# A change to a kernel

A Trainium2 kernel in Tile for eight cores. Each change is traced through the code before it is run; then its result is given, and at the end why.

## The inputs

From the reference program:

~~~python
kernel_name = 'mk_conv_attn_hybrid_d2_conv_nhwc128_r2_903b48'
~~~

The reference program's inputs, by name, type and shape, before any split over the cores:

~~~text
x: bfloat16 [16, 32, 32, 64]
L0_conv_gn_scale: bfloat16 [64]
L0_conv_gn_bias: bfloat16 [64]
L0_conv_wq: bfloat16 [64, 64]
L0_conv_bq: bfloat16 [64]
L0_conv_wk: bfloat16 [64, 64]
L0_conv_bk: bfloat16 [64]
L0_conv_wv: bfloat16 [64, 64]
L0_conv_bv: bfloat16 [64]
L0_conv_wo: bfloat16 [64, 64]
L0_conv_bo: bfloat16 [64]
L1_attn_Wq: bfloat16 [64, 64]
L1_attn_Wk: bfloat16 [64, 64]
L1_attn_Wv: bfloat16 [64, 64]
L1_ffn_gate_w: bfloat16 [32, 64]
L1_ffn_gate_b: bfloat16 [32]
L1_ffn_weight1: bfloat16 [32, 65, 256]
L1_ffn_weight2: bfloat16 [32, 257, 64]
~~~

## The kernel

This version passes the check below.

~~~python
import heapq
import numpy as np
import ml_dtypes
from contextlib import ExitStack
from concourse import mybir, bass
from concourse.libnrt import PhysicalAddress, get_dma_mask_from_physical, logical_to_physical_core_id
A = mybir.AluOpType
F = mybir.ActivationFunctionType
E = mybir.EngineType
AX = mybir.AxisListType.X
BF = mybir.dt.bfloat16
F32 = mybir.dt.float32
I32 = mybir.dt.int32
BIG = 1e30
LATER = 3000.0
FIRST = 30000.0
POST = ("ggga", "ggga", "xxxa", "vvva", "ggga", "xgga", "xdxa", "smvb")
def input_shard_spec():
    return {"x": (("core_a", "core_b", "hbm"), None, None, None)}
def constants():
    i, k = np.arange(128)[:, None], np.arange(128)[None, :]
    parts = [
        ("ident", np.eye(128)),
        ("grp", np.where(i // 4 == k // 4, 1.0 / 4096, 0.0)),
        ("trim", np.where(i <= k, 0.0, -BIG)),
        ("ones", np.ones((128, 128))),
        ("fold", np.where(i % 64 == np.arange(64)[None, :], 1.0, 0.0)),
        ("par", np.where(i // 64 == np.arange(32)[None, :] % 2, 1.0, 0.0)),
        ("fold32", np.where(i % 32 == np.arange(32)[None, :], 1.0, 0.0)),
        ("cen", np.concatenate([np.eye(128, 64) - 1.0 / 64, np.full((128, 1), 1.0 / 64)], axis=1)),
    ]
    at, rng = 0, {}
    for n, a in parts:
        rng[n] = (at, at + a.shape[1])
        at += a.shape[1]
    return np.concatenate([a for _, a in parts], axis=1).astype(ml_dtypes.bfloat16), rng
class Root:
    def __init__(self, shape, make, tag=None, bufs=0, psum=False, at=0.0):
        self.shape, self.make, self.tag, self.bufs, self.psum, self.at = shape, make, tag, bufs, psum, at
        self.tile, self.log, self.left, self.free = None, [], 0, 0.0
        self.log_ops, self.open, self.f32, self.by = set(), False, False, None
    def __getitem__(self, idx):
        return Ref(self, idx if isinstance(idx, tuple) else (idx,))
    def get(self):
        if self.tile is None:
            self.tile = self.make()
        return self.tile
class Ref:
    def __init__(self, root, idx, chain=()):
        self.root, self.idx, self.chain = root, idx, chain
        box, size = [], 1
        for d, n in enumerate(root.shape):
            i = idx[d] if d < len(idx) else slice(None)
            r = range(n)[i] if isinstance(i, slice) else range(i, i + 1)
            box.append((min(r), max(r) + 1))
            size *= len(r) if d else 1
        self.box, self.size = ([(0, n) for n in root.shape] if root.psum else box), size
    def _with(self, *c):
        return Ref(self.root, self.idx, self.chain + (c,))
    def __getitem__(self, idx):
        return self._with("__getitem__", (idx,), {})
    def __getattr__(self, name):
        if name not in ("rearrange", "unsqueeze", "to_broadcast", "bitcast"):
            raise AttributeError(name)
        return lambda *a, **k: self._with(name, a, k)
    def get(self):
        x = self.root.get()[self.idx]
        for name, a, k in self.chain:
            x = getattr(x, name)(*a, **k)
        return x
class Op:
    def __lt__(self, other):
        return self.n < other.n
    def __init__(self, n, engs, method, args, kw):
        self.n, self.engs, self.method, self.args, self.kw = n, engs, method, args, kw
        self.deps, self.users, self.roots = {}, [], []
class Plan:
    LAT = {("PE", "PE"): 0.0, ("DVE", "DVE"): 127.0, ("ACT", "ACT"): 143.0, ("POOL", "POOL"): 100.0, ("POOL", "DVE"): 80.0, ("ACT", "DVE"): 142.0}
    WARM, warm = 230.0, None
    def __init__(self, engines):
        self.engines, self.ops, self.direct, self.clock, self.tags, self.boost, self.phase = engines, [], False, {}, {}, 0.0, 0
    def __getattr__(self, name):
        raise AttributeError(name)
    def engine(self, name):
        plan = self
        class Proxy:
            def __getattr__(self, method):
                return lambda *a, **k: plan.call(name, method, a, k)
        return Proxy()
    def cost(self, eng, method, writes, reads, kw):
        n = max([r.size for r in writes + reads])
        out = writes[0]
        if eng == "PE":
            cols = (kw_or(reads, 1).size if method == "matmul" else 128)
            f32 = reads[0].root.f32
            return max(27.0, cols / 1.94) * (4 if f32 else 1) + (100 if f32 else 0)
        if eng == "ACT":
            ptr = sum(isinstance(kw.get(k), Ref) for k in ("bias", "scale", "accum_out"))
            return 52 + 0.833 * n + 93 * ptr + (42 if n < 8 else 0)
        if eng == "DVE":
            if method == "bn_stats":
                return 135.0
            if method == "bn_aggr":
                return 75.0
            if method == "memset":
                return 10 + n * (0.26 if not out.root.f32 else 0.52)
            half = not out.root.f32 and all(not r.root.f32 for r in reads) and method in ("tensor_copy", "tensor_tensor")
            if method == "scalar_tensor_tensor" or (method == "tensor_scalar" and isinstance(kw.get("scalar2"), Ref)):
                return 60 + 1.29 * out.size
            m = out.size if method in ("tensor_copy", "tensor_tensor", "tensor_scalar", "memset") else n
            return 64 + m * (0.52 if half else 1.05)
        if method == "memset":
            return 30 + n * 0.9
        if kw.get("op") == A.pow:
            return 983.0
        if method == "tensor_copy":
            return 60 + 1.1 * n
        return 80 + 2.3 * out.size
    def call(self, eng, method, args, kw):
        engs = eng.split("|")
        if self.direct:
            return self.emit("DVE" if engs[0] == "POOL" else engs[0], method, args, kw)
        op = Op(len(self.ops), engs, method, args, kw)
        pos = [a for a in args if isinstance(a, Ref)]
        named = {k: x for k, x in kw.items() if isinstance(x, Ref)}
        writes = [named[k] for k in ("out", "accum_out") if k in named]
        if not writes:
            writes, pos = pos[:1], pos[1:]
        reads = pos + [x for k, x in named.items() if k not in ("out", "accum_out")]
        op.durs = {e: 1283.0 if method == "preload_act_table_set" else self.cost(e, method, writes, reads, kw) for e in engs}
        op.at, op.boost, op.crit, op.phase = 0.0, self.boost, False, self.phase
        for refs, wr in ((reads, False), (writes, True)):
            for r in refs:
                root = r.root
                op.at = max(op.at, root.at)
                if op not in root.log_ops:
                    root.log_ops.add(op)
                    root.left += 1
                    op.roots.append(root)
                for other, box, w in root.log:
                    if other is not op and (w or wr) and all(a < d and c < b for (a, b), (c, d) in zip(box, r.box)):
                        self.dep(op, other)
        for refs, wr in ((reads, False), (writes, True)):
            for r in refs:
                r.root.log.append((op, r.box, wr))
        self.ops.append(op)
        return op
    def emit(self, eng, method, args, kw):
        f = lambda x: x.get() if isinstance(x, Ref) else x
        if eng == "ACT" and method == "tensor_copy":
            method = "copy"
        return getattr(self.engines[eng], method)(*[f(a) for a in args], **{k: f(x) for k, x in kw.items()})
    def dep(self, op, other, lat=None):
        if other not in op.deps:
            other.users.append(op)
            op.deps[other] = lat
    def lat(self, a, b):
        return self.LAT.get((a, b), 195.0 if a == "PE" else 180.0)
    def start(self, op, e):
        start = max([self.clock.get(e, 0.0), op.at] + [d.end + (self.lat(d.eng, e) if l is None else l) for d, l in op.deps.items()])
        for root in op.roots:
            if root.psum and root.by not in (None, e):
                start = max(start, root.free + self.lat(root.by, e))
            if root.tag and not root.open:
                used = self.tags.setdefault(root.tag, [])
                if root.tag == "psum_m" and any(d not in root.log_ops and not hasattr(d, "end") for o in root.log_ops if o.engs == ["PE"] for d in o.deps):
                    return None
                if len(used) >= root.bufs:
                    old = used[-root.bufs]
                    if old.left:
                        return None
                    start = max(start, old.free + 60.0)
        return start
    def issue(self, phase):
        busy = self.clock
        for op in reversed(self.ops):
            op.level = min(op.durs.values()) + max([150.0 + u.level if op.deps is not None and u.deps[op] is None else u.deps[op] + u.level
                                                    for u in op.users if hasattr(u, "level")], default=0.0)
        ops = [op for op in self.ops if op.phase == phase]
        waiting = {op: sum(not hasattr(d, "end") for d in op.deps) for op in ops}
        ready = {e: [op for op in ops if e in op.engs and waiting[op] == 0] for e in self.engines}
        exps = sum(op.crit for op in ops)
        left = len(ops)
        while left:
            best = None
            for e, lst in ready.items():
                cand = [(st, -op.level - op.boost, op) for op in lst for st in (self.start(op, e),) if st is not None]
                if not cand:
                    continue
                first, _, lead = min(cand)
                slack = max(40.0, min(160.0, 0.3 * lead.durs[e]))
                start, _, op = min((c for c in cand if c[0] <= first + slack), key=lambda c: c[1:])
                if best is None or start < best[0]:
                    best = (start, op, e)
            if best is None:
                raise RuntimeError("no instruction can start")
            start, op, e = best
            if len(op.engs) > 1:
                def finish(e2):
                    st = self.start(op, e2)
                    queue = sum(o.durs[e2] for o in ready[e2] if o is not op and o.level + o.boost > op.level + op.boost and len(o.engs) == 1)
                    return st + op.durs[e2] + 1.0 * queue
                e = min(op.engs, key=finish)
                start = self.start(op, e)
            op.eng = e
            if e == "PE" and self.warm:
                for _ in range(int((start - busy.get(e, 400.0) - 60.0) // self.WARM)):
                    self.warm()
            op.end = start + op.durs[e]
            busy[e] = op.end
            exps -= op.crit
            for root in op.roots:
                if root.tag and not root.open:
                    root.open = True
                    self.tags.setdefault(root.tag, []).append(root)
                root.left -= 1
                root.free, root.by = max(root.free, op.end), e
            for e2 in op.engs:
                ready[e2].remove(op)
            for u in op.users:
                if u in waiting:
                    waiting[u] -= 1
                    if waiting[u] == 0:
                        for e2 in u.engs:
                            ready[e2].append(u)
            self.emit(e, op.method, op.args, op.kw)
            left -= 1
        self.ops = [op for op in self.ops if op.phase != phase]
def kw_or(reads, i):
    return reads[i] if len(reads) > i else reads[-1]
def kernel(tc, ins, outs):
    nc = tc.nc
    plan = Plan({"DVE": nc.vector, "ACT": nc.scalar, "POOL": nc.gpsimd, "PE": nc.tensor})
    v, s, g, t, vg, va, vga = [plan.engine(n) for n in ("DVE", "ACT", "POOL", "PE", "DVE|POOL", "DVE|ACT", "DVE|POOL|ACT")]
    x = ins["x"].rearrange("b h w c -> b (h w) c")
    out = outs[0].rearrange("b h w c -> b (h w) c")
    cnp, crng = constants()
    ncst = cnp.shape[1]
    c_dram = nc.inline_tensor(cnp, name="consts")
    with ExitStack() as ctx:
        cp = ctx.enter_context(tc.sbuf_pool(name="consts", bufs=1))
        wp = ctx.enter_context(tc.sbuf_pool(name="work", bufs=1))
        pp = ctx.enter_context(tc.sbuf_pool(name="probs", bufs=12))
        ps_s = ctx.enter_context(tc.psum_pool(name="ps_s", bufs=3))
        ps_w = ctx.enter_context(tc.psum_pool(name="ps_w", bufs=1))
        ps_o = ctx.enter_context(tc.psum_pool(name="ps_o", bufs=2))
        ps_m = ctx.enter_context(tc.psum_pool(name="ps_m", bufs=2))
        dp = ctx.enter_context(tc.tile_pool(name="dr", bufs=1, space=bass.MemoryType.DRAM))
        def root(shape, dt, make, **k):
            r = Root(shape, make, **k)
            r.f32 = dt == F32
            return r
        def sb(shape, dt, name, at=0.0):
            tile = cp.tile(shape, dt, name=name)
            return root(shape, dt, lambda: tile, at=at)
        def work(shape, dt, name, bufs=2):
            return root(shape, dt, lambda: wp.tile(shape, dt, name=name, tag=name, bufs=bufs), tag=name, bufs=bufs)
        def psum(tag, shape, dt, name):
            pool = {"s": ps_s, "o": ps_o, "m": ps_m}[tag]
            return root(shape, dt, lambda: pool.tile(shape, dt, name=name, tag=tag), tag="psum_" + tag, bufs=3 if tag == "s" else 2, psum=True)
        order = ctx.enter_context(ExitStack())
        order.enter_context(tc.manual_schedule())
        nc.scalar.preload_act_table_set("natural_log_exp_and_others")
        zeros = cp.tile([128, 256], BF, name="zeros")
        idle = ps_w.tile([128, 256], F32, name="idle")
        nc.vector.memset(zeros[:], 0.0)
        plan.warm = lambda: nc.tensor.matmul(idle[:], zeros[:, 0:128], zeros[:], start=True, stop=True)
        xt = sb([128, 8, 130], BF, "xt", at=4400.0)
        cst = sb([128, 256], BF, "cst", at=4900.0)
        cst2 = sb([128, ncst - 256], BF, "cst2", at=6300.0)
        wqkv = sb([64, 3, 64], BF, "wqkv", at=5200.0)
        wo = sb([128, 64], BF, "wo", at=5700.0)
        vecs = sb([128, 4], BF, "vecs", at=5400.0)
        bo2 = sb([128, 64], BF, "bo2", at=6500.0)
        w1 = sb([64, 3, 64], BF, "w1", at=13500.0)
        gw = sb([32, 64], BF, "gw", at=13500.0)
        fw1 = sb([128, 16, 256], BF, "fw1", at=14000.0)
        fw2 = sb([128, 2, 32, 64], BF, "fw2", at=19500.0)
        fb1 = sb([32, 256], BF, "fb1", at=15500.0)
        fb2 = sb([32, 2, 64], BF, "fb2", at=15500.0)
        nc.sync.dma_start(out=xt[:, :, 0:64].get(), in_=x[0].rearrange("(j p) c -> p j c", p=128))
        nc.scalar.dma_start(out=cst[:].get(), in_=c_dram[:, 0:256])
        nc.sync.dma_start(out=xt[:, :, 64:128].get(), in_=x[1].rearrange("(j p) c -> p j c", p=128))
        nc.scalar.dma_start(out=wqkv[:, 0].get(), in_=ins["L0_conv_wq"][:, :])
        nc.scalar.dma_start(out=wqkv[:, 1].get(), in_=ins["L0_conv_wk"][:, :])
        for i, n in enumerate(("L0_conv_gn_scale", "L0_conv_gn_bias")):
            nc.gpsimd.dma_start(out=vecs[:, i:i + 1].get(), in_=ins[n].rearrange("(o c) -> o c", o=1).to_broadcast([2, 64]))
        for i, n in enumerate(("L0_conv_bq", "L0_conv_bv")):
            nc.gpsimd.dma_start(out=vecs[:, 2 + i:3 + i].get(), in_=ins[n].rearrange("(o c) -> o c", o=1).to_broadcast([2, 64]))
        nc.sync.dma_start(out=wqkv[:, 2].get(), in_=ins["L0_conv_wv"][:, :])
        for h in range(2):
            nc.sync.dma_start(out=wo[64 * h:64 * h + 64].get(), in_=ins["L0_conv_wo"][:, :])
        nc.vector.memset(bo2[:].get(), 0.0)
        for h in range(2):
            nc.scalar.dma_start(out=bo2[64 * h:64 * h + 1].get(), in_=ins["L0_conv_bo"].rearrange("(o c) -> o c", o=1))
        nc.sync.dma_start(out=cst2[:].get(), in_=c_dram[:, 256:])
        for i, n in enumerate(("L1_attn_Wq", "L1_attn_Wk", "L1_attn_Wv")):
            nc.sync.dma_start(out=w1[:, i].get(), in_=ins[n][:, :])
        nc.sync.dma_start(out=gw[:].get(), in_=ins["L1_ffn_gate_w"][:, :])
        fwin = ins["L1_ffn_weight1"].rearrange("(a two) d h -> two d a h", two=2)
        nc.sync.dma_start(out=fb1[:].get(), in_=ins["L1_ffn_weight1"][:, 64, :])
        nc.sync.dma_start(out=fb2[:].get(), in_=ins["L1_ffn_weight2"][:, 256:257, :].to_broadcast([32, 2, 64]))
        for h in range(2):
            nc.sync.dma_start(out=fw1[64 * h:64 * h + 64].get(), in_=fwin[h, 0:64])
        for h in range(2):
            nc.sync.dma_start(out=fw2[:, h].get(), in_=ins["L1_ffn_weight2"][:, 128 * h:128 * h + 128, :].rearrange("e d o -> d e o"))
        def cc_(n):
            a, b = crng[n]
            return cst[:, a:b] if b <= 256 else cst2[:, a - 256:b - 256]
        ident, grp, trim, ones = cc_("ident"), cc_("grp"), cc_("trim"), cc_("ones")
        fold, par, fold32, cen = cc_("fold"), cc_("par"), cc_("fold32"), cc_("cen")
        v.memset(xt[:, :, 128:129], 1.0)
        eps6, eps5 = sb([128, 1], F32, "eps6"), sb([128, 1], F32, "eps5")
        v.memset(eps6[:], 1e-6)
        v.memset(eps5[:], 1e-5)
        gbd, wbd = sb([128, 128], BF, "gbd"), sb([128, 128], BF, "wbd")
        v.memset(gbd[:], 0.0)
        v.memset(wbd[:], 0.0)
        U = sb([128, 1024], BF, "U")
        xT = [sb([128, 1024], BF, f"xT{b}") for b in range(2)]
        for b in range(2):
            v.memset(xT[b][64 * (1 - b):64 * (1 - b) + 64, :], 0.0)
        V0 = [sb([128, 8, 65], BF, f"V0{b}") for b in range(2)]
        T1 = [sb([128, 1024], BF, f"T1{b}") for b in range(2)]
        U1 = [sb([128, 1024], BF, f"U1{b}") for b in range(2)]
        V1 = [sb([128, 8, 66], BF, f"V1{b}") for b in range(2)]
        T2 = [sb([128, 1024], BF, f"T2{b}") for b in range(2)]
        y1 = [sb([128, 8, 64], F32, f"y1{b}") for b in range(2)]
        yc1 = [sb([128, 8, 64], F32, f"yc1{b}") for b in range(2)]
        ag1 = [sb([128, 8, 2], F32, f"ag1{b}") for b in range(2)]
        yc2 = [sb([128, 8, 64], F32, f"yc2{b}") for b in range(2)]
        y2 = [sb([128, 8, 64], F32, f"y2{b}") for b in range(2)]
        y2h = [sb([128, 2, 4, 64], BF, f"y2h{b}") for b in range(2)]
        tn1 = [sb([128, 8, 128], BF, f"tn1{b}") for b in range(2)]
        tn2 = [sb([128, 8, 2, 64], BF, f"tn2{b}") for b in range(2)]
        fin = [sb([128, 8, 64], BF, f"fin{b}") for b in range(2)]
        rls = sb([128, 8, 4], F32, "rls")
        m1, w1vT, gT4 = sb([128, 128], BF, "m1"), sb([128, 65], BF, "w1vT"), sb([128, 4, 128], BF, "gT4")
        for b in range(2):
            g.memset(V0[b][:, :, 64:65], 1.0)
            g.memset(V1[b][:, :, 65:66], 1.0)
        for tt in (m1, w1vT):
            g.memset(tt[:], 0.0)
        for b in range(2):
            g.memset(tn1[b][:, :, 64:128], 0.0)
        g.memset(gT4[:], 0.0)
        grpf = sb([128, 128], F32, "grpf")
        v.tensor_copy(out=grpf[:], in_=grp)
        gram = psum("m", [128, 129], F32, "gram")
        for j in range(8):
            t.matmul(gram[:], xt[:, j, 0:128], xt[:, j, 0:129], start=j == 0, stop=j == 7)
        wT = sb([64, 3, 2, 64], BF, "wT")
        me = work([128, 2], F32, "me", 1)
        junk = work([128, 128], F32, "junk", 1)
        late = [[], []]
        def xt_half(h):
            p = psum("s", [128, 512], BF, "xTp")
            for i in range(4):
                t.transpose(p[:, 128 * i:128 * i + 128], xt[:, 4 * h + i, 0:128], ident)
            late[h].append(s.copy(out=xT[0][0:64, 512 * h:512 * h + 512], in_=p[0:64, :]))
            late[h].append(s.copy(out=xT[1][64:128, 512 * h:512 * h + 512], in_=p[64:128, :]))
        xt_half(0)
        v.tensor_copy(out=me[:, 0:1], in_=gram[:, 128:129])
        v.scalar_tensor_tensor(out=junk[:], in0=gram[:, 0:128], scalar=1.0, in1=ident, op0=A.mult, op1=A.mult, accum_out=me[:, 1:2])
        pw = psum("o", [64, 3, 64], BF, "p_wT")
        for i in range(3):
            t.transpose(pw[:, i], wqkv[:, i], ident[0:64, 0:64])
        gp = psum("m", [128, 2], F32, "gp")
        t.matmul(gp[:], grpf[:], me[:], start=True, stop=True)
        xt_half(1)
        v.tensor_copy(out=wT[:], in_=pw[:].unsqueeze(2).to_broadcast([64, 3, 2, 64]))
        wqT, wkT, wvT = [wT[:, i].rearrange("d a c -> d (a c)") for i in range(3)]
        gm = work([128, 2], F32, "gm", 1)
        v.tensor_copy(out=gm[:], in_=gp[:])
        pg = psum("o", [128, 2, 64], F32, "p_g")
        t.matmul(pg[:, 0], wqT, wT[:, 1, 0], start=True, stop=True)
        t.matmul(pg[:, 1], wvT, wo[0:64, :], start=True, stop=True)
        nvar = work([128, 1], F32, "nvar", 1)
        v.scalar_tensor_tensor(out=nvar[:], in0=gm[:, 0:1], scalar=gm[:, 0:1], in1=gm[:, 1:2], op0=A.mult, op1=A.subtract)
        v.tensor_scalar(out=nvar[:], in0=nvar[:], scalar1=0.0, scalar2=None, op0=A.min)
        rs = work([128, 1], F32, "rs", 1)
        s.activation(out=rs[:], in_=nvar[:], func=F.Ln, bias=eps6[:], scale=-1.0)
        first = s.activation(out=rs[:], in_=rs[:], func=F.Exp, scale=-0.5)
        for op in late[1]:
            op.deps.pop(first, None)
            plan.dep(op, first, 0.0)
        for r in (slice(0, 64), slice(64, 128)):
            v.tensor_scalar(out=gbd[r, r], in0=pg[r, 0], scalar1=0.125, scalar2=None, op0=A.mult)
        nbq = sb([64, 1], BF, "nbq")
        v.tensor_scalar(out=nbq[:], in0=vecs[0:64, 2:3], scalar1=-0.125, scalar2=None, op0=A.mult)
        Av, nB = sb([128, 1], F32, "Av"), sb([128, 1], BF, "nB")
        v.tensor_tensor(out=Av[:], in0=vecs[:, 0:1], in1=rs[:], op=A.mult)
        v.scalar_tensor_tensor(out=nB[:], in0=gm[:, 0:1], scalar=Av[:], in1=vecs[:, 1:2], op0=A.mult, op1=A.subtract)
        gs = sb([128, 128], BF, "gs")
        first = v.tensor_scalar(out=gs[:], in0=gbd[:], scalar1=Av[:], scalar2=None, op0=A.mult)
        pb = psum("m", [128, 1], F32, "p_b")
        t.matmul(pb[:], wkT, nbq[:], start=True, stop=False)
        t.matmul(pb[:], gbd[:], nB[:], start=False, stop=True)
        biasA = sb([128, 1], F32, "biasA")
        v.scalar_tensor_tensor(out=biasA[:], in0=pb[:], scalar=-1.0, in1=Av[:], op0=A.mult, op1=A.mult)
        for h in range(2):
            hc = slice(512 * h, 512 * h + 512)
            up = psum("m" if h == 0 else "o", [128, 512], F32, "up")
            for b in range(2):
                t.matmul(up[:], gs[:], xT[b][:, hc], start=b == 0, stop=b == 1)
            if h == 0:
                s.activation(out=U[:, hc], in_=up[:], func=F.Identity, scale=Av[:], bias=biasA[:])
            else:
                v.tensor_scalar(out=U[:, hc], in0=up[:], scalar1=Av[:], scalar2=biasA[:], op0=A.mult, op1=A.add)
        for r in (slice(0, 64), slice(64, 128)):
            v.tensor_copy(out=wbd[r, r], in_=pg[r, 1])
        rv = sb([128, 128], BF, "rv")
        v.tensor_scalar(out=rv[:], in0=wbd[:], scalar1=Av[:], scalar2=None, op0=A.mult)
        bw = work([128, 128], BF, "bw", 1)
        for h in range(2):
            r = slice(64 * h, 64 * h + 64)
            rx = slice(64 - 64 * h, 128 - 64 * h)
            op = v.scalar_tensor_tensor(out=bw[r, rx], in0=wo[r], scalar=vecs[r, 3:4], in1=bo2[r], op0=A.mult, op1=A.add)
            plan.dep(op, first, 0.0)
            v.tensor_scalar(out=bw[r, r], in0=wbd[r, r], scalar1=nB[r], scalar2=-1.0, op0=A.mult, op1=A.mult)
        for b in range(2):
            for h in range(2):
                vp = psum("m", [128, 4, 64], F32, "vp")
                for j in range(4):
                    t.matmul(vp[:, j], xT[b][:, 512 * h + 128 * j:512 * h + 128 * j + 128], rv[:, 64 * b:64 * b + 64], start=j == 0, stop=False, skip_group_check=True)
                t.matmul(vp[:], ones, bw[:, 64 * b:64 * b + 64].unsqueeze(1).to_broadcast([128, 4, 64]), start=False, stop=True, skip_group_check=True)
                v.tensor_copy(out=V0[b][:, 4 * h:4 * h + 4, 0:64], in_=vp[:])
        bT = sb([128, 3, 32], BF, "bT")
        p = psum("m", [64, 64], F32, "p_m1")
        t.matmul(p[:], w1[:, 0], w1[:, 1], start=True, stop=True)
        v.tensor_scalar(out=m1[0:64, 0:64], in0=p[:], scalar1=0.125, scalar2=None, op0=A.mult)
        p = psum("m", [64, 97], F32, "p_v1")
        t.matmul(p[:, 0:65], w1[:, 2], cen[0:64, :], start=True, stop=True)
        t.matmul(p[:, 65:97], gw[:], ident[0:32, 0:32], start=True, stop=True)
        v.tensor_copy(out=w1vT[0:64, :], in_=p[:, 0:65])
        for q in range(4):
            v.tensor_copy(out=gT4[0:64, q, 32 * q:32 * q + 32], in_=p[:, 65:97])
        p = psum("m", [128, 3, 32], BF, "p_bT")
        for h in range(2):
            t.transpose(p[:, h], fb1[:, 128 * h:128 * h + 128], ident[0:32, 0:32])
        t.transpose(p[:, 2], fb2[:].rearrange("e a o -> e (a o)"), ident[0:32, 0:32])
        v.tensor_copy(out=bT[:], in_=p[:])
        onef = sb([128, 128], F32, "onef")
        g.memset(onef[:], 1.0)
        nhalf = sb([128, 4], F32, "nhalf")
        g.memset(nhalf[:], -0.5)
        def rowmax(K, Uq, h, causal):
            nm = work([2, 512], BF, "nmrow", 2)
            for i in range(4):
                j = 4 * h + i
                w = 128 * (j + 1) if causal else 1024
                mx = work([128, 3], F32, "mx", 2)
                for c, k0 in enumerate(range(0, w, 512)):
                    sp = psum("s", [128, 512], F32, "sp")
                    kw = min(512, w - k0)
                    dg = causal and k0 + kw == w
                    t.matmul(sp[:, 0:kw], Uq[:, 128 * j:128 * j + 128], K[:, k0:k0 + kw], start=True, stop=not dg, skip_group_check=True)
                    if dg:
                        t.matmul(sp[:, kw - 128:kw], trim, ident, start=False, stop=True, skip_group_check=True)
                    v.tensor_reduce(out=mx[:, c:c + 1], in_=sp[:, 0:kw], op=A.max, axis=AX)
                if w > 512:
                    v.tensor_tensor(out=mx[:, 0:1], in0=mx[:, 0:1], in1=mx[:, 1:2], op=A.max)
                hl = work([128, 2], BF, "hl", 2)
                v.tensor_scalar(out=hl[:, 0:1], in0=mx[:, 0:1], scalar1=-1.0, scalar2=None, op0=A.mult)
                v.scalar_tensor_tensor(out=hl[:, 1:2], in0=mx[:, 0:1], scalar=-1.0, in1=hl[:, 0:1], op0=A.mult, op1=A.subtract)
                p = psum("m", [2, 128], BF, "p_hl")
                t.transpose(p[:], hl[:], ident)
                v.tensor_copy(out=nm[:, 128 * i:128 * i + 128], in_=p[:])
            return nm
        def halves(order, guard):
            todo = []
            for n, (K, Uq, V, h, causal, tail) in enumerate(order):
                dg = 4 * h if causal else 99
                if not causal:
                    groups = [[(i, 0)] for i in range(8)]
                else:
                    groups = [[(i, 0)] for i in range(dg)]
                    groups += [[(dg, 0)], [(dg + 1, 128), (dg + 3, 384)], [(dg + 2, 256)]]
                for gi, gr in enumerate(groups):
                    todo.append((n, gr, gi == 0, gi == len(groups) - 1, dg))
            state = {}
            def scores(wk):
                n, gr, first, _, dg = wk
                K, Uq, V, h, causal, tail = order[n]
                if first and guard:
                    state[n, "nm"] = rowmax(K, Uq, h, causal)
                sp = psum("s", [128, 512], F32, "sp")
                off, place = 0, []
                for kb, q0 in gr:
                    w = 512 - q0
                    diag = kb >= dg
                    t.matmul(sp[:, off:off + w], K[:, 128 * kb:128 * kb + 128], Uq[:, 512 * h + q0:512 * h + 512],
                             start=off % 512 == 0, stop=not (diag or guard), skip_group_check=True)
                    if guard:
                        t.matmul(sp[:, off:off + w], ones[0:2, :], state[n, "nm"][:, q0:512], start=False, stop=not diag, skip_group_check=True)
                    if diag:
                        t.matmul(sp[:, off:off + 128], ident, trim, start=False, stop=True, skip_group_check=True)
                    place.append((kb, q0, off, w))
                    off += w
                return sp, place, off
            last_exp = last_s = None
            for wk in todo:
                at = len(plan.ops)
                sp, place, width = scores(wk)
                if not plan.direct:
                    mine = [o for o in plan.ops[at:] if sp in o.roots]
                    if last_s is not None:
                        plan.dep(mine[0], last_s)
                    last_s = mine[-1]
                n, gr, first, lastg, dg = wk
                K, Uq, V, h, causal, tail = order[n]
                pt = root([128, 512], BF, lambda: pp.tile([128, 512], BF, name="pt", tag="pt"), tag="pt", bufs=12)
                op = s.activation(out=pt[:, 0:width], in_=sp[:, 0:width], func=F.Exp)
                if last_exp is not None and not plan.direct:
                    plan.dep(op, last_exp, 0.0)
                if not plan.direct:
                    op.crit = True
                last_exp = op
                if first:
                    state[n] = psum("o", [128, 4, 66 if causal else 65], F32, "o")
                o = state[n]
                for pi, (kb, q0, o0, w) in enumerate(place):
                    for c in range(w // 128):
                        j = q0 // 128 + c
                        lastk = (dg + 2 if j == 3 else dg + j) if causal else 7
                        t.matmul(o[:, j], pt[:, o0 + 128 * c:o0 + 128 * c + 128], V[:, kb, :],
                                 start=first and pi == 0 and j == 0, stop=kb == lastk, skip_group_check=True)
                if lastg:
                    tail(o)
        def norm_scale(ss, slot, scale):
            rr = work([128, 4], F32, "lrr", 4)
            if POST[slot][3] == "g" and not plan.direct:
                g.tensor_scalar(out=rr[:], in0=ss, scalar1=scale, scalar2=1e-5, op0=A.mult, op1=A.add)
                g.tensor_tensor(out=rr[:], in0=rr[:], in1=nhalf[:], op=A.pow)
            else:
                boost, plan.boost = plan.boost, 1000000.0 if POST[slot][3] == "a" else plan.boost
                s.activation(out=rr[:], in_=ss, func=F.Ln, bias=eps5[:], scale=scale)
                s.activation(out=rr[:], in_=rr[:], func=F.Exp, scale=-0.5)
                plan.boost = boost
            return rr
        def to_T(tnz, h, T):
            p = psum("m", [128, 512], BF, "p_tT")
            for i in range(4):
                t.transpose(p[:, 128 * i:128 * i + 128], tnz[:, 4 * h + i], ident)
            va.tensor_copy(out=T[:, 512 * h:512 * h + 512], in_=p[:])
        def centered_norm(o, slot, h, b):
            hs = slice(4 * h, 4 * h + 4)
            rl = rls[:, slot]
            yc, mode = yc2[b], POST[slot]
            v.reciprocal(out=rl, in_=o[:, :, 65])
            if mode[0] == "s":
                for i in range(4):
                    v.scalar_tensor_tensor(out=yc[:, 4 * h + i], in0=o[:, i, 0:64], scalar=rl[:, i:i + 1], in1=yc1[b][:, 4 * h + i], op0=A.mult, op1=A.add)
            else:
                v.tensor_tensor(out=yc[:, hs], in0=o[:, :, 0:64], in1=rl.unsqueeze(2).to_broadcast([128, 4, 64]), op=A.mult)
                {"g": g, "v": v, "x": vg}[mode[0]].tensor_tensor(out=yc[:, hs], in0=yc[:, hs], in1=yc1[b][:, hs], op=A.add)
            mean = work([128, 4], F32, "lmean", 4)
            ss = work([128, 4], F32, "lss", 4)
            sq = work([128, 4, 64], F32, "lsq", 4)
            if mode[1] in "gvx":
                {"g": g, "v": v, "x": vg}[mode[1]].tensor_tensor(out=sq[:], in0=yc[:, hs], in1=yc[:, hs], op=A.mult)
                v.tensor_reduce(out=ss[:], in_=sq[:], op=A.add, axis=AX)
            else:
                for i in range(4):
                    yi = yc[:, 4 * h + i]
                    if i in {"d": (), "m": (0, 1), "n": (0, 1, 2), "a": (0, 1, 2, 3)}[mode[1]]:
                        s.activation(out=sq[:, i], in_=yi, func=F.Square, accum_out=ss[:, i:i + 1])
                    else:
                        v.scalar_tensor_tensor(out=sq[:, i], in0=yi, scalar=1.0, in1=yi, op0=A.mult, op1=A.mult, accum_out=ss[:, i:i + 1])
            v.tensor_tensor(out=mean[:], in0=o[:, :, 64], in1=rl, op=A.mult)
            rr = norm_scale(ss[:], slot, 1.0 / 64)
            {"g": g, "v": v, "x": vg}[mode[2]].tensor_tensor(out=tn1[b][:, hs, 0:64], in0=yc[:, hs], in1=rr[:].unsqueeze(2).to_broadcast([128, 4, 64]), op=A.mult)
            to_T(tn1[b], h, T2[b])
            g.tensor_copy(out=tn2[b][:, hs], in_=tn1[b][:, hs, 0:64].unsqueeze(2).to_broadcast([128, 4, 2, 64]))
            g.tensor_tensor(out=mean[:], in0=mean[:], in1=ag1[b][:, hs, 0], op=A.add)
            g.tensor_tensor(out=y2[b][:, hs], in0=yc[:, hs], in1=mean[:].unsqueeze(2).to_broadcast([128, 4, 64]), op=A.add)
            if h == 1:
                g.tensor_copy(out=y2h[b][:, 0], in_=y2[b][:, hs])
                g.tensor_tensor(out=y2h[b][:, 1], in0=y2[b][:, hs], in1=y2h[b][:, 0], op=A.subtract)
        def residual_norm(o, slot, h, xin, yout, ag, yc, tnz, T):
            hs = slice(4 * h, 4 * h + 4)
            ag, yc = ag[:, hs], yc[:, hs]
            rl = rls[:, slot]
            v.reciprocal(out=rl, in_=o[:, :, 64])
            v.tensor_tensor(out=yout[:, hs], in0=o[:, :, 0:64], in1=rl.unsqueeze(2).to_broadcast([128, 4, 64]), op=A.mult)
            e1, e2, e3 = [{"g": g, "v": v, "x": vg}[c] for c in POST[slot][:3]]
            e1.tensor_tensor(out=yout[:, hs], in0=yout[:, hs], in1=xin(hs), op=A.add)
            stt = work([128, 4, 6], F32, "lst", 4)
            for i in range(4):
                v.bn_stats(out=stt[:, i], in_=yout[:, 4 * h + i])
            for i in range(4):
                v.bn_aggr(out=ag[:, i], in_=stt[:, i])
            rr = norm_scale(ag[:, :, 1], slot, 1.0)
            e2.tensor_tensor(out=yc, in0=yout[:, hs], in1=ag[:, :, 0].unsqueeze(2).to_broadcast([128, 4, 64]), op=A.subtract)
            e3.tensor_tensor(out=tnz[:, hs, 0:64], in0=yc, in1=rr[:].unsqueeze(2).to_broadcast([128, 4, 64]), op=A.mult)
            to_T(tnz, h, T)
        def l0_tail(b, h):
            def f(o):
                residual_norm(o, 2 * b + h, h, lambda i: xt[:, i, 64 * b:64 * b + 64], y1[b], ag1[b], yc1[b], tn1[b], T1[b])
                hc = slice(512 * h, 512 * h + 512)
                p = psum("m", [128, 512], F32, "p_u1")
                t.matmul(p[:], m1[:], T1[b][:, hc], start=True, stop=True)
                va.tensor_copy(out=U1[b][:, hc], in_=p[:])
                p = psum("m", [128, 4, 65], F32, "p_vv")
                for i in range(4):
                    j = 4 * h + i
                    t.matmul(p[:, i], T1[b][:, 128 * j:128 * j + 128], w1vT[:], start=True, stop=True)
                va.tensor_copy(out=V1[b][:, 4 * h:4 * h + 4, 0:65], in_=p[:])
            return f
        def l1_tail(b, h):
            return lambda o: centered_norm(o, 4 + 2 * b + h, h, b)
        def ftile(shape, dt, name):
            return work(shape, dt, name, 2)
        counts = sb([128, 34], F32, "counts")
        want = sb([1, 34], F32, "want")
        flag = sb([1, 1], I32, "flag")
        g.memset(want[:, 0:2], 256.0)
        g.memset(want[:, 2:34], 128.0)
        mm_ = [sb([128, 256], BF, f"mm{b}") for b in range(2)]
        pooled_ = [sb([128, 32], BF, f"pooled{b}") for b in range(2)]
        table = [None]
        hg_ = [sb([128, 2, 32], BF, f"hg{b}") for b in range(2)]
        oe_ = [sb([128, 64], BF, f"oe{b}") for b in range(2)]
        maskz_ = [sb([128, 32], F32, f"maskz{b}") for b in range(2)]
        exact, exps = [False], []
        def check():
            lo, hi = ftile([128, 32], F32, "lo"), ftile([128, 32], F32, "hi")
            rl = rls[:].rearrange("p a b -> p (a b)")
            g.tensor_scalar(out=lo[:], in0=rl, scalar1=1e-20, scalar2=None, op0=A.is_ge)
            g.tensor_scalar(out=hi[:], in0=rl, scalar1=1e20, scalar2=None, op0=A.is_le)
            g.tensor_tensor(out=counts[:, 2:34], in0=lo[:], in1=hi[:], op=A.mult)
            p = psum("o", [1, 34], F32, "p_flag")
            t.matmul(p[:], onef[:, 0:1], counts[:], start=True, stop=True)
            ok, good = ftile([1, 34], F32, "ok"), ftile([1, 1], F32, "good")
            v.scalar_tensor_tensor(out=ok[:], in0=p[:], scalar=1.0, in1=want[:], op0=A.mult, op1=A.is_equal, accum_out=good[:])
            v.tensor_scalar(out=flag[:], in0=good[:], scalar1=33.5, scalar2=None, op0=A.is_lt)
        psums = [lambda shape, dt, name: psum("s", shape, dt, name), lambda shape, dt, name: psum("m", shape, dt, name)]
        def ffn_select(b):
            ps = psums[b]
            pl = ps([128, 256], F32, "p_lg")
            for q in range(4):
                t.matmul(pl[:], gT4[:, q], T2[b][:, 256 * q:256 * q + 256], start=q == 0, stop=q == 3)
            pl2 = pl
            if not plan.direct:
                pl2 = ps([128, 256], F32, "p_lg2")
                for q in range(4):
                    t.matmul(pl2[:], gT4[:, q], T2[b][:, 256 * q:256 * q + 256], start=q == 0, stop=q == 3)
            m8 = ftile([128, 8], F32, "m8")
            v.max(out=m8[:], in_=pl[:])
            cand = ftile([32, 4, 8], F32, "cand")
            for q in range(4):
                vg.tensor_copy(out=cand[:, q], in_=m8[32 * q:32 * q + 32, :])
            top = ftile([32, 8], F32, "top")
            v.max(out=top[:], in_=cand[:].rearrange("p a b -> p (a b)"))
            vm = ftile([128, 2], F32, "vm")
            for q in range(4):
                vg.tensor_copy(out=vm[32 * q:32 * q + 32, :], in_=top[:, 0:8:7])
            nm = ftile([128, 1], F32, "nm")
            v.tensor_scalar(out=nm[:], in0=vm[:, 0:1], scalar1=-1.0, scalar2=None, op0=A.mult)
            sel = ftile([128, 256], BF, "sel")
            if not exact[0]:
                v.tensor_scalar(out=sel[:], in0=pl[:], scalar1=vm[:, 1:2], scalar2=0.0, op0=A.is_ge, op1=A.add, accum_out=counts[:, b:b + 1])
            else:
                lg = ftile([32, 1024], F32, "lg")
                for h in range(2):
                    p = ps([32, 512], F32, "p_lg32")
                    t.matmul(p[:], gT4[:, 0, 0:32], T2[b][:, 512 * h:512 * h + 512], start=True, stop=True)
                    v.tensor_copy(out=lg[:, 512 * h:512 * h + 512], in_=p[:])
                v.max(out=top[:], in_=lg[:])
                v.match_replace(out=lg[:], in_to_replace=top[:], in_values=lg[:], imm_value=BIG)
                for q in range(4):
                    v.tensor_scalar(out=sel[32 * q:32 * q + 32, :], in0=lg[:, 256 * q:256 * q + 256], scalar1=0.1 * BIG, scalar2=None, op0=A.is_ge)
            pe = ftile([128, 256], BF, "pe")
            z = ftile([128, 1], F32, "z")
            last = s.activation(out=pe[:], in_=pl2[:], func=F.Exp, bias=nm[:], accum_out=z[:])
            if not plan.direct:
                exps.append(last)
            mm = mm_[b]
            v.tensor_tensor(out=mm[:], in0=sel[:], in1=pe[:], op=A.mult)
            zd = ftile([128, 32], F32, "zd")
            v.tensor_scalar(out=zd[:], in0=fold32, scalar1=z[:], scalar2=None, op0=A.mult)
            return mm, zd
        def ffn_hidden(b, mm, zd):
            ps = psums[b]
            pm = ps([128, 2, 128], F32, "p_mT")
            for jj in range(2):
                t.matmul(pm[:, jj], mm[:, 128 * jj:128 * jj + 128], ident, start=True, stop=True)
            mT = ftile([128, 2, 128], BF, "mT")
            va.tensor_copy(out=mT[:], in_=pm[:])
            pz = ps([128, 32], F32, "p_z")
            t.matmul(pz[:], onef[:], zd[:], start=True, stop=True)
            zi = ftile([128, 32], F32, "zi")
            v.reciprocal(out=zi[:], in_=pz[:])
            maskz = maskz_[b]
            v.tensor_tensor(out=maskz[:], in0=zi[:], in1=par, op=A.mult)
            po = ps([128, 32], F32, "p_pool")
            for j in range(8):
                t.matmul(po[:], tn2[b][:, j].rearrange("p a c -> p (a c)"), mT[:, j % 2, 32 * (j // 2):32 * (j // 2) + 32], start=j == 0, stop=j == 7)
            pooled = pooled_[b]
            v.tensor_tensor(out=pooled[:], in0=po[:], in1=maskz[:], op=A.mult)
            return pooled, maskz
        def ffn_expand(b, pooled):
            ps = psums[b]
            ph = ps([128, 2, 32], F32, "p_h")
            for a in range(16):
                for h in range(2):
                    t.matmul(ph[:, h, 2 * a:2 * a + 2], fw1[:, a, 128 * h:128 * h + 128], pooled[:, 2 * a:2 * a + 2],
                             start=a == 0 and h == 0, stop=False, skip_group_check=True)
            t.matmul(ph[:].rearrange("p h e -> p (h e)"), ident, bT[:, 0:2].rearrange("p h e -> p (h e)"), start=False, stop=True, skip_group_check=True)
            return ph
        def ffn_gelu(b, ph):
            op = s.activation(out=hg_[b][:], in_=ph[:], func=F.Gelu)
            if not plan.direct:
                plan.dep(op, table[0], 0.0)
        def ffn_out(b):
            ps = psums[b]
            hg = hg_[b]
            p2 = ps([128, 32], F32, "p_o2")
            for a in range(16):
                for h in range(2):
                    t.matmul(p2[:, 2 * a:2 * a + 2], fw2[:, h, 2 * a:2 * a + 2, :].rearrange("p e o -> p (e o)"), hg[:, h, 2 * a:2 * a + 2],
                             start=a == 0 and h == 0, stop=False, skip_group_check=True)
            t.matmul(p2[:], ident, bT[:, 2], start=False, stop=True, skip_group_check=True)
            return p2
        def ffn_scatter(b, mm, maskz, p2):
            ps = psums[b]
            o2 = ftile([128, 32], BF, "o2")
            v.tensor_tensor(out=o2[:], in0=p2[:], in1=maskz[:], op=A.mult)
            p3 = ps([128, 64], F32, "p_o3")
            for q in range(4):
                last = t.matmul(p3[32 * q:32 * q + 32, :], o2[:], fold, start=True, stop=True, skip_group_check=True)
            va.tensor_copy(out=oe_[b][:], in_=p3[:])
            for q in range(4):
                p4 = psum("o", [128, 2, 64], F32, "p_sc") if q < 2 else ps([128, 2, 64], F32, "p_sc")
                r = slice(32 * q, 32 * q + 32)
                qs = slice(2 * q, 2 * q + 2)
                if q >= 2:
                    for i in range(2):
                        op = t.matmul(p4[:], ident, y2h[b][:, i, 2 * q - 4:2 * q - 2], start=i == 0, stop=False, skip_group_check=True)
                        if not plan.direct:
                            plan.dep(op, last, 0.0)
                for jj in range(2):
                    t.matmul(p4[:, jj], mm[r, 128 * jj:128 * jj + 128], oe_[b][r, :], start=q < 2, stop=True, skip_group_check=True)
                if q >= 2:
                    s.copy(out=fin[b][:, qs], in_=p4[:])
                else:
                    v.tensor_tensor(out=fin[b][:, qs], in0=p4[:], in1=y2[b][:, qs], op=A.add)
        def L0(b, h):
            return (xT[b], U, V0[b], h, False, l0_tail(b, h))
        def L1(b, h):
            return (T1[b], U1[b], V1[b], h, True, l1_tail(b, h))
        gat = dp.tile([2, 8, 1024, 64], BF, name="gat")
        with tc.collective(replica_groups=[list(range(8))], shared_outs=[gat[:]], sems=2) as cc:
            def own(b):
                nc.scalar.dma_start(out=out[b].rearrange("(j p) c -> p j c", p=128), in_=fin[b][:].get())
            def send(b):
                for arm in tc.SwitchCoreId([E.Pool, E.SP]):
                    lgc = arm.logical
                    rank = lgc % 8
                    base = lgc % 128 - rank
                    phys = lambda r: logical_to_physical_core_id(base + r, arm.node_id_4)
                    dst = phys(0)
                    pa = PhysicalAddress.from_phys(dst)
                    if rank == 0:
                        if b == 0:
                            cc.wait_entry_barrier(synchronizes=[gat[:]])
                        n = sum(get_dma_mask_from_physical(phys(r), dst).bit_count() for r in range(1, 8))
                        cc.wait_inc(cc.sems[b], n, acquire=[gat[b]])
                        nc.sync.dma_start(out=out.rearrange("(r two) (k y) c -> two r k (y c)", two=2, k=64)[b, 1:8],
                                          in_=gat[b, 1:8].rearrange("r (k y) c -> r k (y c)", k=64))
                    else:
                        cc.remote_dma(gat[b, rank].rearrange("(j p) c -> p j c", p=128), fin[b][:].get(), remote_sem=cc.sems[b],
                                      pid=pa.pnc, routing_id=pa.rid, dma_engine_mask=get_dma_mask_from_physical(arm.pa.phys, dst))
            seq = [L0(0, 0), L0(0, 1), L0(1, 0), L0(1, 1), L1(0, 0), L1(0, 1), L1(1, 0), L1(1, 1)]
            halves(seq, False)
            mm, hid, p2 = [], [], []
            for b in range(2):
                plan.boost = FIRST * (1 - b)
                mm.append(ffn_select(b))
            plan.boost = 0.0
            check()
            table[0] = s.preload_act_table_set("gelu_and_others")
            for op in exps:
                plan.dep(table[0], op, 0.0)
            for b in range(2):
                plan.boost = LATER * (1 - b)
                hid.append(ffn_hidden(b, *mm[b]))
                plan.phase = b
                ffn_gelu(b, ffn_expand(b, hid[b][0]))
                p2.append(ffn_out(b))
            plan.phase = 1
            for b in range(2):
                plan.boost = FIRST * (1 - b)
                ffn_scatter(b, mm[b][0], hid[b][1], p2[b])
            plan.boost = 0.0
            plan.issue(0)
            redo = nc.values_load(flag[:].get(), engines=[E.PE, E.DVE, E.Activation, E.Pool, E.SP], min_val=0, max_val=1)
            with tc.If(redo == 0) as safe:
                cc.rebase()
                plan.issue(1)
                for b in range(2):
                    own(b)
                for b in range(2):
                    send(b)
            with safe.Else():
                cc.rebase()
                plan.direct, exact[0] = True, True
                halves(seq, True)
                for b in range(2):
                    sel = ffn_select(b)
                    ffn_gelu(b, ffn_expand(b, ffn_hidden(b, *sel)[0]))
                    ffn_scatter(b, sel[0], hid[b][1], ffn_out(b))
                for b in range(2):
                    own(b)
                for b in range(2):
                    send(b)
            order.close()
~~~

## The check

Each version is built for the chip and then run in the instruction-level simulator with its race detector on. The run must end, and the outputs must be finite and agree with the reference within bounds. A version can fail by a data race, a semaphore race, a deadlock, NaN or inf, wrong values, a read of memory that it has not written, or a refusal by the build. The simulator fills memory that was never written with NaN and refuses most reads of bytes that still belong to an earlier tile. Tile gives a tile its slot at its first write; tiles of one tag take their slots in the order in which the code first writes them, while other ready work may be reordered; a deadlock over slots is found when the kernel is built. The race detector takes semaphore waits and drains, with what follows from them, as order. Queue order serves between TensorE's matmuls and transposes, except in the row-tile case below; on another engine it does not order a compute instruction's write after an earlier compute instruction's read, whatever the distance. It also counts as data races, when nothing orders them, two engines on one PSUM bank and 32-partition quadrant, reads included; two matmuls from different row tiles of one tiling mode into one bank and quadrant; and two Pool instructions in which different Q7 cores both read or both write the same 16 partitions, the cores being counted from each operand's start partition. A wait on an engine's compute instruction covers its earlier compute instructions. Most reads of SBUF or PSUM bytes last written under another tensor's name are refused, padding included.

## Change 1, to the kernel above

~~~diff
--- before.py
+++ after.py
@@ -13,8 +13,9 @@
 I32 = mybir.dt.int32
 BIG = 1e30
 LATER = 3000.0
+TAIL = 5000.0
 FIRST = 30000.0
-POST = ("ggga", "ggga", "xxxa", "vvva", "ggga", "xgga", "xdxa", "smvb")
+POST = ("ggga", "ggga", "xxxa", "vvva", "ggga", "xgga", "xdxg", "smvb")
 def input_shard_spec():
     return {"x": (("core_a", "core_b", "hbm"), None, None, None)}
 def constants():
@@ -545,6 +546,7 @@
             va.tensor_copy(out=T[:, 512 * h:512 * h + 512], in_=p[:])
         def centered_norm(o, slot, h, b):
             hs = slice(4 * h, 4 * h + 4)
+            plan.boost = TAIL * (1 - b)
             rl = rls[:, slot]
             yc, mode = yc2[b], POST[slot]
             v.reciprocal(out=rl, in_=o[:, :, 65])
@@ -572,11 +574,17 @@
             {"g": g, "v": v, "x": vg}[mode[2]].tensor_tensor(out=tn1[b][:, hs, 0:64], in0=yc[:, hs], in1=rr[:].unsqueeze(2).to_broadcast([128, 4, 64]), op=A.mult)
             to_T(tn1[b], h, T2[b])
             g.tensor_copy(out=tn2[b][:, hs], in_=tn1[b][:, hs, 0:64].unsqueeze(2).to_broadcast([128, 4, 2, 64]))
-            g.tensor_tensor(out=mean[:], in0=mean[:], in1=ag1[b][:, hs, 0], op=A.add)
-            g.tensor_tensor(out=y2[b][:, hs], in0=yc[:, hs], in1=mean[:].unsqueeze(2).to_broadcast([128, 4, 64]), op=A.add)
-            if h == 1:
-                g.tensor_copy(out=y2h[b][:, 0], in_=y2[b][:, hs])
-                g.tensor_tensor(out=y2h[b][:, 1], in0=y2[b][:, hs], in1=y2h[b][:, 0], op=A.subtract)
+            plan.boost = 0.0
+            means[b][h] = mean
+        means = [[None, None], [None, None]]
+        def residual(b):
+            for h in (1, 0):
+                hs, mean = slice(4 * h, 4 * h + 4), means[b][h]
+                g.tensor_tensor(out=mean[:], in0=mean[:], in1=ag1[b][:, hs, 0], op=A.add)
+                g.tensor_tensor(out=y2[b][:, hs], in0=yc2[b][:, hs], in1=mean[:].unsqueeze(2).to_broadcast([128, 4, 64]), op=A.add)
+                if h == 1:
+                    g.tensor_copy(out=y2h[b][:, 0], in_=y2[b][:, hs])
+                    g.tensor_tensor(out=y2h[b][:, 1], in0=y2[b][:, hs], in1=y2h[b][:, 0], op=A.subtract)
         def residual_norm(o, slot, h, xin, yout, ag, yc, tnz, T):
             hs = slice(4 * h, 4 * h + 4)
             ag, yc = ag[:, hs], yc[:, hs]
@@ -626,9 +634,11 @@
         def check():
             lo, hi = ftile([128, 32], F32, "lo"), ftile([128, 32], F32, "hi")
             rl = rls[:].rearrange("p a b -> p (a b)")
+            boost, plan.boost = plan.boost, FIRST
             g.tensor_scalar(out=lo[:], in0=rl, scalar1=1e-20, scalar2=None, op0=A.is_ge)
             g.tensor_scalar(out=hi[:], in0=rl, scalar1=1e20, scalar2=None, op0=A.is_le)
             g.tensor_tensor(out=counts[:, 2:34], in0=lo[:], in1=hi[:], op=A.mult)
+            plan.boost = boost
             p = psum("o", [1, 34], F32, "p_flag")
             t.matmul(p[:], onef[:, 0:1], counts[:], start=True, stop=True)
             ok, good = ftile([1, 34], F32, "ok"), ftile([1, 1], F32, "good")
@@ -777,6 +787,10 @@
             for b in range(2):
                 plan.boost = FIRST * (1 - b)
                 mm.append(ffn_select(b))
+            plan.boost = -FIRST
+            at = len(plan.ops)
+            residual(0)
+            plan.dep(plan.ops[at], exps[0], 0.0)
             plan.boost = 0.0
             check()
             table[0] = s.preload_act_table_set("gelu_and_others")
@@ -789,6 +803,7 @@
                 ffn_gelu(b, ffn_expand(b, hid[b][0]))
                 p2.append(ffn_out(b))
             plan.phase = 1
+            residual(1)
             for b in range(2):
                 plan.boost = FIRST * (1 - b)
                 ffn_scatter(b, mm[b][0], hid[b][1], p2[b])
@@ -807,6 +822,7 @@
                 plan.direct, exact[0] = True, True
                 halves(seq, True)
                 for b in range(2):
+                    residual(b)
                     sel = ffn_select(b)
                     ffn_gelu(b, ffn_expand(b, ffn_hidden(b, *sel)[0]))
                     ffn_scatter(b, sel[0], hid[b][1], ffn_out(b))
~~~

### Trace

**Step 1. The hunks in order.**
- Constants: `TAIL = 5000.0` is new, and `POST[6]` goes from `"xdxa"` to `"xdxg"`. This touches `norm_scale` for slot 6 (b=1, h=0), tag `lrr`, and `nhalf`.
- `centered_norm` head: `plan.boost = TAIL * (1 - b)`.
- `centered_norm` end: the Pool block that makes `y2` and `y2h` moves to `residual(b)`. The `mean` root (tag `lmean`, `bufs` 4) is kept in `means[b][h]`.
- `check`: a boost surrounds three Pool instructions.
- Main body: `residual(0)` follows both `ffn_select` calls, and its first op gets a plan edge from `exps[0]`.
- Phase 1: `residual(1)` comes before `ffn_scatter`.
- Else arm: `residual(b)` comes at the head of each b.

**Step 2. Does the `g` branch of `norm_scale` have legal, written operands?** For slot 6, `mode[1]` is `d`, so four `v.scalar_tensor_tensor(... accum_out=ss[:, i:i + 1])` fill all four columns of `ss`. Then `g.tensor_scalar(out=rr[:], in0=ss, scalar1=scale, scalar2=1e-5, op0=A.mult, op1=A.add)` runs with scale 1/64, followed by `g.tensor_tensor(out=rr[:], in0=rr[:], in1=nhalf[:], op=A.pow)`.

All three tiles are SBUF F32 [128, 4] and start at partition 0. The Trainium skill bars GpSimd only from PSUM, and `ss` is not in PSUM. `nhalf` is `sb([128, 4], F32, "nhalf")` and gets `g.memset(nhalf[:], -0.5)`, which Root logs as a write, so the pow depends on it.

Whether Pool takes `pow` is not stated by the Trainium skill. The planner prices it explicitly (`kw.get("op") == A.pow` returns 983.0), and `nhalf` has no other purpose. That leaves a small open point rather than a finding.

Values: the sum of squares over 64 plus 1e-5 is positive, and raised to -0.5 it equals the old `exp(-0.5 * ln(...))`. `yc` is already centred through `cen`, so the formula is the same. No NaN arises here.

**Step 3. Can the two Pool instructions race?** `rr` is written and then updated in place. The Trainium skill says that Q7 core k serves partitions 16k to 16k+15 of every instruction and that cores are not held together between instructions. Every operand starts at partition 0, so each core meets only its own partitions, and the dependency is tracked through the tile's accesses. Closed.

**Step 4. Do the held `mean` tiles run out of slots?** `lmean` is requested only in `mean = work([128, 4], F32, "lmean", 4)`. In the planned path `centered_norm` runs for slots 4, 5, 6 and 7, so there are four requests for four slots.
- First trip: `len(used)` is 0.
- Middle trip (slot 6): it is 2.
- Last trip (slot 7): it is 3, so `len(used) >= root.bufs` is false.

No planned tile waits for `old.left`. The planner's "no instruction can start" cannot come from this tag.

**Step 5. Does the Else arm reuse a slot that is still held?** `halves(seq, True)` asks for four more `lmean` tiles, numbers 5 to 8. Numbers 1 and 2 had their last reader in `residual(0)`, issued by `plan.issue(0)` before the If. Numbers 3 and 4 have their last reader in `residual(1)`, issued by `plan.issue(1)` inside the If, whose code precedes the Else in program order. Their releases are therefore already traced when tiles 7 and 8 are first written.

A tile crossing into the If in this way is nothing new. `p2[0]` (tag `s`) is written in phase 0, because `plan.phase = b` is 0 there, and it is read by `ffn_scatter` in phase 1; the Else then cycles tag `s`. The late `p_sc` tiles last read in the If likewise give their slots to the Else. No cycle of waits forms.

**Step 6. Does the Else read a stale `mean`?** Each direct `centered_norm` runs `means[b][h] = mean`, overwriting the entry before `residual(b)` runs, which is after all of `halves`. `call` sends `POOL` to `DVE` in direct mode, and all operands there are SBUF. `y2` and `y2h` are written before `ffn_scatter` of the same b. Slot 6 takes the Ln/Exp branch there because of `and not plan.direct`.

**Step 7. Are the moved reads still intact?** `residual` reads `yc2[b]`, `ag1[b]` and `mean`. `yc2[b][:, hs]` is written only in `centered_norm` of that b and h. `ag1[b]` is written only in `residual_norm` of that b and h, in L0. `mean` is private to its call. Nothing overwrites any of them between the old place and the new one, and `y2` gets the same numbers.

The order `for h in (1, 0)` makes `y2[:, 4:8]`, then `y2h`, then `y2[:, 0:4]`. `ffn_scatter` reads `y2[b][:, qs]` for q 0 and 1 (blocks 0 to 3) and `y2h` for q 2 and 3. Both calls trace earlier than the scatter, so every read has an earlier logged write.

**Step 8. Is the added plan edge circular or misaimed?** `at = len(plan.ops)` is taken just before `residual(0)`, so `plan.ops[at]` is the add to `mean` for b=0, h=1. `exps[0]` is the exp of `ffn_select(0)`. It depends on `pl2` and `nm`, never on `y2`. The edge points from a lower index to a higher one, so the reversed `level` loop has the user's level ready, and `waiting` counts the edge before `issue(0)`. Both ops have phase 0. No phase-0 op consumes `residual(0)`, so its boost of -30000 only delays it.

For `residual(1)`, all inputs have `end` set from phase 0, so `waiting` starts at 0 for its first op.

**Step 9. Do the boosts break a planner guard?** Boost enters only `cand` and `finish`, never `start`. Issue still requires all dependencies, so the emitted order follows data.

Could another order take slots that an unfinished producer needs?
- `psum_m`: roots refuse to open while an outside dependency of their matmuls lacks `end`, so `p_lg` of b=1 cannot shut out `p_tT`.
- `s`: early opening of the two `p_lg` roots of b=0 leaves one of three slots for scores.
- `o`: `p_flag` opens only when `counts` is complete.

`plan.boost` returns to 0.0 at the end of `centered_norm`, and `norm_scale` and `check` restore what they saved.

**Step 10. Does the ACT table order suffer?** Slot 6 drops its Ln and Exp. Slot 7 (`b`) keeps them at boost 0. `table[0]` depends on both `exps`; `exps[1]` needs `T2[1]`, which needs slot 7's `rr`. The gelu load cannot precede that Ln or Exp.

**Step 11. Weighing.** No step reached a fault. The riskiest new access is the If-arm read of `means[1]` by `residual(1)`, whose slots the Else reuses. It is closed by `work([128, 4], F32, "lmean", 4)`, with four planned tiles, and by the release preceding the Else. What remains is Pool `pow` legality and the changed greedy schedule. The forecast is that the version passes.

Verdict before the run: it passes the check (chance of passing: 86 in 100).

### Result

The version deadlocked.

~~~text
concourse.bass_interp.DeadlockException: Deadlock detected!
Tile lmean_3604 (needed by I-3605, InstTensorTensor from kernel.py::153) is waiting for a slot of tag 'lmean' (without tag= or offset=, a tile's tag is its name) of pool 'work' (bufs=4); all of that tag's slots are held by lmean_1052, lmean_3356, lmean_3505, lmean_952.
If the tiles on a line above must be live at the same time, raise bufs= for their tag or give some of them another tag.
Core 0, ins I-3609, InstTensorTensor from kernel.py::153 deadlocked waiting for instruction I-3605, InstTensorTensor from kernel.py::153 to start in instruction I-3609
Core 0, ins I-3611, InstMatmult from kernel.py::153 deadlocked waiting for instruction I-3609, InstTensorTensor from kernel.py::153 to complete in instruction I-3611
Core 0, ins I-3614, InstMatmult from kernel.py::153 deadlocked waiting for instruction
~~~

## Trying a fix

Tile lmean_3604, needed by I-3605, finds all four 'lmean' slots held by lmean_952, lmean_1052, lmean_3356 and lmean_3505. `centered_norm` fills four before the If. `residual(0)` frees two; `residual(1)`, after `plan.phase = 1`, reads the other two inside the If. These are likely 952 and 1052: a tile made before the construct and read in an arm evidently stays held through the Else, contrary to step 5. `halves(seq, True)` then makes four more, each kept until `residual(b)`, which follows all of `halves`: likely 3356 and 3505, then 3604 finds nothing. I-3609 and I-3611 wait behind I-3605; the last line is cut. The moved `mean` reads set this off. Two held plus four live need six slots; eight gives each of the eight requests its own. The slip is in this one tag: `residual` otherwise reads only `sb` tiles.

~~~diff
--- before.py
+++ after.py
@@ -557,5 +557,5 @@
                 v.tensor_tensor(out=yc[:, hs], in0=o[:, :, 0:64], in1=rl.unsqueeze(2).to_broadcast([128, 4, 64]), op=A.mult)
                 {"g": g, "v": v, "x": vg}[mode[0]].tensor_tensor(out=yc[:, hs], in0=yc[:, hs], in1=yc1[b][:, hs], op=A.add)
-            mean = work([128, 4], F32, "lmean", 4)
+            mean = work([128, 4], F32, "lmean", 8)
             ss = work([128, 4], F32, "lss", 4)
             sq = work([128, 4, 64], F32, "lsq", 4)
~~~

With eight slots for four planned and four Else tiles, no `mean` waits for a release, wherever the If reads end. The planned order is unchanged, since four requests never reached the old limit either. The four extra small SBUF tiles of 16 data bytes per partition fit easily. What remains is a fault hidden by the deadlock: Pool `pow` in slot 6, its accuracy, or a hazard in the reordered schedule. None is visible, so passing is likely. Chance of passing: 86 in 100.

The patched version passed the check.

The run confirms that with eight `lmean` slots the build finishes and the check passes, slot 6 with Pool `pow` included; nothing was run on a chip. It does not test six slots, nor show which numbers belong to which pair. The patch cures the fault for the check, adds no order and keeps the whole change, for four more small SBUF buffers. Another place to mend is `mean` itself, as a fixed `sb` tile per b with a column range for each h.

## Why change 1 failed

The deciding rule is that a slot comes free only after all accesses of its tile, and that a tile made before the If and last read in the If arm frees no slot for the Else. The first half is how slots work in Tile; no printed line gives the second, but the message bears it out. The Else requests four `lmean` tiles and one of them waits, so at least one of the four holders was made before the If. In the passing kernel `centered_norm` itself read `mean` last, in phase 0 or inside the Else's `halves`, so each slot came free once that call's own reads were done.

On a chip. The build stops while the instructions are being ordered, so no program exists and nothing reaches a chip.

The trace in hindsight. Step 5 went wrong: "Their releases are therefore already traced when tiles 7 and 8 are first written." It assumed that a last read traced in the If arm frees the slot for the Else. The arms are alternatives, and the Else does not run the If arm's `residual(1)`: its own `residual(b)` reads the new means.

Step 5 also never asked when tiles 5 and 6 come back. `halves(seq, True)` precedes the loop holding `residual(b)`, so the Else alone needs four slots at once.

The comparison with `p2[0]` was false comfort: it is one crossing tile in a tag of three, and the other slots still cycle.

Step 4's count of four planned requests is right, but covers only the planned path. Step 11 rested on step 5. Step 2's open point, Pool `pow` in slot 6, is kept by the patched version, so it failed nothing in the simulator.

To carry over. When a change moves a rotating tile's last reader into an If arm or past a loop, recount the tag's live tiles in the Else too: the tiles crossing the branch plus those the Else holds until its own reader must fit in `bufs`.
